# A change to a kernel

A Trainium2 kernel in raw Bass for eight cores. Each change is traced through the code before it is run; then its result is given, and at the end why.

## The inputs

From the reference program:

~~~python
kernel_name = 'mk_recurrent_d1_jaxref_1024_ae3cca'
def setup_inputs(seed: int = 0):
    np.random.seed(seed)
    _w = jnp.asarray
    def _L0_attn_setup():
        import jax, jax.numpy as jnp
        import numpy as np
        B_SZ, L, H, P = (4, 4096, 1024, 1024)
        R_MIN, R_MAX, MAX_PHASE = (0.0, 1.0, 6.28)
        key = jax.random.key(seed)
        ks = jax.random.split(key, 8)
        inputs = jax.random.normal(ks[0], (B_SZ, L, H), dtype=jnp.float32)
        u1 = jax.random.uniform(ks[1], (P,))
        nu = -0.5 * jnp.log(u1 * (R_MAX ** 2 - R_MIN ** 2) + R_MIN ** 2)
        nu_log = jnp.log(nu)
        u2 = jax.random.uniform(ks[2], (P,))
        theta_log = jnp.log(MAX_PHASE * u2)
        B_re = jax.random.normal(ks[3], (P, H)) * jnp.sqrt(0.5 / P)
        B_im = jax.random.normal(ks[4], (P, H)) * jnp.sqrt(0.5 / P)
        C_re = jax.random.normal(ks[5], (H, P)) * jnp.sqrt(1.0 / H)
        C_im = jax.random.normal(ks[6], (H, P)) * jnp.sqrt(1.0 / H)
        D = jax.random.normal(ks[7], (H,))
        diag_lambda = jnp.exp(-jnp.exp(nu_log) + 1j * jnp.exp(theta_log))
        gamma_log = jnp.log(jnp.sqrt(1.0 - jnp.abs(diag_lambda) ** 2))
        return {'inputs': inputs, 'nu_log': nu_log.astype(jnp.float32), 'theta_log': theta_log.astype(jnp.float32), 'B_re': B_re.astype(jnp.float32), 'B_im': B_im.astype(jnp.float32), 'C_re': C_re.astype(jnp.float32), 'C_im': C_im.astype(jnp.float32), 'D': D.astype(jnp.float32), 'gamma_log': gamma_log.astype(jnp.float32)}
    _L0_attn_in = _L0_attn_setup()
    def _L0_ffn_setup():
        import jax, jax.numpy as jnp
        import numpy as np
        HIDDEN = 1024
        INTER = 4096
        key = jax.random.key(seed)
        k1, k2, k3, k4, k5 = jax.random.split(key, 5)
        hidden_states = jax.random.normal(k1, (4, 2048, HIDDEN), dtype=jnp.float32)
        W1 = jax.random.normal(k2, (HIDDEN, INTER), dtype=jnp.float32) * (1.0 / np.sqrt(HIDDEN))
        b1 = jax.random.normal(k3, (INTER,), dtype=jnp.float32) * 0.02
        W2 = jax.random.normal(k4, (INTER, HIDDEN), dtype=jnp.float32) * (1.0 / np.sqrt(INTER))
        b2 = jax.random.normal(k5, (HIDDEN,), dtype=jnp.float32) * 0.02
        return {'hidden_states': hidden_states, 'W1': W1, 'b1': b1, 'W2': W2, 'b2': b2}
    _L0_ffn_in = _L0_ffn_setup()
    _d = {
        "L0_attn_inputs": _L0_attn_in["inputs"],
        "L0_attn_nu_log": _L0_attn_in["nu_log"],
        "L0_attn_theta_log": _L0_attn_in["theta_log"],
        "L0_attn_B_re": _L0_attn_in["B_re"],
        "L0_attn_B_im": _L0_attn_in["B_im"],
        "L0_attn_C_re": _L0_attn_in["C_re"],
        "L0_attn_C_im": _L0_attn_in["C_im"],
        "L0_attn_D": _L0_attn_in["D"],
        "L0_attn_gamma_log": _L0_attn_in["gamma_log"],
        "L0_ffn_W1": _L0_ffn_in["W1"],
        "L0_ffn_b1": _L0_ffn_in["b1"],
        "L0_ffn_W2": _L0_ffn_in["W2"],
        "L0_ffn_b2": _L0_ffn_in["b2"],
    }
    _x0 = _d["L0_attn_inputs"]
    _d["L0_attn_inputs"] = jax.random.normal(jax.random.fold_in(jax.random.key(seed), 1), (8, 8192, 1024), dtype=_x0.dtype)
    del _x0
    return _d
~~~

## The kernel

This version passes the check below. Parts that the changes do not touch are left out, as marked.

~~~python
import numpy as np
from contextlib import ExitStack
import concourse.bass as bass
import concourse.mybir as mybir
from concourse.bass_utils import run_bass_kernel_spmd
F32 = mybir.dt.float32
BF16 = mybir.dt.bfloat16
AF = mybir.ActivationFunctionType
ALU = mybir.AluOpType
H = 1024
I = 4096
T = 8192
N = 512
# ... lines 14 to 16 left out
TB = N // 128
EPS = 1e-5
# ... lines 19 to 21 left out
K0 = 2
ORDER = []
for _i in range(4):
    ORDER += [("B", _i), ("W1", 2 * _i), ("W1", 2 * _i + 1)]
FIRST = (ORDER + [("W2", _i) for _i in range(4)] + [("C", 0), ("C", 1)]
         + [("W2", _i) for _i in range(4, 8)] + [("C", 2), ("C", 3)])
NCH = len(FIRST)
PLACE = {c: i for i, c in enumerate(FIRST)}
# ... lines 30 to 36 stand in the diff
N_ALL = len(STEPS)
INDEX = {c: n for n, c in enumerate(STEPS)}
SLOTS = 6
GATE_SLOT = 6
SLOT, BEFORE = [], []
_free, _last = [0, 1, 2, GATE_SLOT], {}
for _n in range(N_ALL):
    if _n == N_COPY:
# ... lines 45 to 51 stand in the diff
    BEFORE.append(_last.get(_s))
    _last[_s] = _n
CASTS, LOADS, KEEPS, ORIGS = [], [], [], []
for _n in range(N_ALL):
    _b = BEFORE[_n]
    _c, _l, _k, _o = (CASTS[_b], LOADS[_b], KEEPS[_b], ORIGS[_b]) if _b is not None else (0, 0, 0, 0)
    CASTS.append(_c + (_n < NCH))
# ... lines 59 to 65 stand in the diff
OUTS = [(0, 0, 0), (0, 0, 1), (1, 1, 0), (1, 1, 1), (1, 0, 0), (1, 0, 1), (0, 1, 0), (0, 1, 1)]
P0, P1, P2, P3 = (4, 5), (6, 7), (0, 1), (2, 3)
OUT_BANK = [P0[0], P0[1], P2[0], P2[1], P3[0], P3[1], P1[0], P1[1]]
def build_program():
    nc = bass.Bass("TRN2", target_bir_lowering=False)
    x_d = nc.dram_tensor("x", [T, H], F32, kind="ExternalInput")
# ... lines 72 to 75 left out
    out_d = nc.dram_tensor("out", [T, H], F32, kind="ExternalOutput")
# ... lines 77 to 81 left out
    def sem(name):
        return es.enter_context(nc.semaphore(name))
# ... lines 84 to 92 left out
    xt = [sb(f"xt{i}", [128, TB * H], F32) for i in range(2)]
# ... lines 94 to 104 left out
    lnp = sb("lnp", [128, 16], F32)
    lnf = sb("lnf", [128, 16], F32)
    gmv = sb("gmv", [128, 8], F32)
    ident = sb("ident", [128, 128], BF16)
    vv = [vx[:, 2 * i * N:2 * (i + 1) * N] for i in range(4)]
    xn = vx
# ... lines 111 to 114 left out
    slots = ring + [gg.bitcast(BF16)]
    xT_of = [xT, ring[3]]
    xsr_of = [xsr, ring[4]]
    xsi_of = [xsi, ring[5]]
    xn_first = [vx, ring[4]]
    PS = es.enter_context(nc.psum_tensor("PS", [128, 4096], F32))
    def bk(b, n=1):
        return PS[:, b * 512:(b + n) * 512]
    d_par = sem("d_par")
    d_rows = sem("d_rows")
    d_x0 = [sem(f"d_x0_{i}") for i in range(TB)]
    d_x = [sem(f"d_x{i}") for i in range(2)]
    d_cast = [sem(f"d_cast{i}") for i in range(SLOTS + 1)]
    d_w = [sem(f"d_w{i}") for i in range(SLOTS)]
    d_keep = [sem(f"d_keep{i}") for i in range(SLOTS + 1)]
    d_sum = [sem(f"d_sum{i}") for i in range(SLOTS)]
# ... lines 131 to 136 stand in the diff
    t_p2 = sem("t_p2")
    t_w2 = sem("t_w2")
# ... lines 139 to 145 left out
    a_vv = sem("a_vv")
    a_h1 = sem("a_h1")
    a_sqrt = sem("a_sqrt")
    a_norm = sem("a_norm")
# ... lines 150 to 156 left out
    v_eps = sem("v_eps")
    v_ln = sem("v_ln")
# ... lines 159 to 162 left out
    v_out = sem("v_out")
    v_m5 = sem("v_m5")
    v_s = sem("v_s")
    v_piece = sem("v_piece")
# ... lines 167 to 170 left out
    c512 = ab[:, 16:24]
    sdp = ab[:, 32:48]
# ... lines 173 to 179 stand in the diff
    def xt_half(k, h):
        return bass.AP(xt[k % 2], h * 512, [[TB * H, 128], [H, TB], [1, 512]])
    def consumed(n):
# ... lines 183 to 189 stand in the diff
                return (t_p2, 4 * (i // 4) + i % 4 + 1) if i % 4 < 3 else (t_w2, 2 * i + 2)
            return (t_p2, 2 * i + 4) if i % 2 == 0 else (t_c, 4 * i + 4)
        kk = k - K0
        if kind == "B":
            return t_bu, 8 * k + 2 * i + 2
# ... lines 195 to 204 left out
    def landed(n):
        if n < NCH:
            return d_cast[SLOT[n]], 16 * CASTS[n]
        return d_w[SLOT[n]], 16 * LOADS[n]
    def kept(n):
        if n >= N_COPY:
# ... lines 211 to 217 stand in the diff
        if kind == "W2":
# ... lines 219 to 222 left out
    def blocks_in(n, loc, count):
        at, step = block_place(*STEPS[n][1:])
        return bass.AP(wt_d.ap().tensor, at + loc * step, [[4096, 128], [step, count], [1, 1024]])
# ... lines 226 to 233 left out
    def piece_rows(t, j):
        g, s, tb = j // 8, (j % 8) // 4, j % 4
        return bass.AP(t.ap().tensor, (s * N + tb * 128) * H + g * 256,
                       [[H, 128], [512, 2], [1, 256]])
    def piece_tile(j):
        if j in (4, 5):
            return yy[:, (j - 4) * 512:(j - 3) * 512]
        if j < 8:
            return vxf[:, (j % 6) * 512:(j % 6 + 1) * 512]
        return xt[1][:, (j - 8) * 512:(j - 7) * 512]
    def halves(ap):
        return ap.rearrange("p (a b) -> p a b", a=2)
    def ended(k, bank):
        if k < K0:
            return 8 + bank + 1
# ... lines 249 to 255 stand in the diff
                if BEFORE[n] < NCH:
                    eng.wait_ge(*kept(BEFORE[n]))
        def keep(n):
            eng.wait_ge(*landed(n))
# ... lines 260 to 272 stand in the diff
            if kind in ("V2", "VC"):
                src, made_of = fast_source(kind, i)
                for c in made_of:
                    eng.wait_ge(*kept(INDEX[(0,) + c]))
            else:
                src = copy_of((kind, i))
                eng.wait_ge(*kept(INDEX[(0, kind, i)]))
            eng.dma_start(ring[SLOT[n]][:, :], src).then_inc(d_w[SLOT[n]], 16)
        for tb in range(TB):
            eng.dma_start(xt[0][:, tb * H:(tb + 1) * H],
                          bass.AP(x_d.ap().tensor, tb * 128 * H, [[H, 128], [1, H]])
                          ).then_inc(d_x0[tb], 16)
# ... lines 285 to 311 stand in the diff
                eng.dma_start(out_rows(k - 1, 0), xt_half(k - 1, 0)).then_inc(d_out[0], 16)
            if c == 7 and k > K0:
                eng.wait_ge(v_out, 8 * k)
                eng.dma_start(out_rows(k - 1, 1), xt_half(k - 1, 1)).then_inc(d_out[1], 16)
# ... lines 316 to 322 stand in the diff
                eng.dma_start(xt[(k + 1) % 2][:, :], x_rows(k + 1)
                              ).then_inc(d_x[(k + 1) % 2], 16)
        k = NSTEP - 1
        for j, (b, h, q) in enumerate(OUTS):
            tb = 2 * b + q
            eng.wait_ge(v_out, 8 * k + j + 1)
            eng.dma_start(bass.AP(out_d.ap().tensor, (k * N + tb * 128) * H + h * 512,
                                  [[H, 128], [1, 512]]),
                          xt[k % 2][:, tb * H + h * 512:tb * H + (h + 1) * 512]
                          ).then_inc(d_out[h], 16)
        eng.wait_ge(d_rows, 32)
# ... lines 334 to 340 stand in the diff
                eng.wait_ge(t_w1, 64)
            if BEFORE[n] is not None:
                eng.wait_ge(*consumed(BEFORE[n]))
                eng.wait_ge(*kept(BEFORE[n]))
            eng.dma_start(slots[SLOT[n]][:, :],
# ... lines 346 to 381 stand in the diff
            eng.wait_ge(*landed(n))
            return slots[SLOT[n]]
        def transposes(k, c):
            b = xT_bank(k, c)
            src = xn_first[k] if k < K0 else xn
            if k >= K0:
                if c >= 2:
                    eng.wait_ge(a_xT, 8 * k + c - 1)
                else:
                    eng.wait_ge(v_c, ended(k - 1, b))
# ... lines 392 to 398 stand in the diff
                                  ident[:, :], start=True, stop=True)
            inst.then_inc(t_xT, 1)
        def bu_first():
            w = chunk(0, "B", 0)
            for c in range(4):
                transposes(0, c)
            for kc in range(CH):
                eng.wait_ge(a_xT, kc + 1)
                for comp in range(2):
                    inst = eng.matmul(bk(comp), w[:, comp * 1024 + kc * 128:
# ... lines 409 to 413 left out
            inst.then_inc(t_bu, 1)
        def bu_of(w, mi, p, right):
            for comp in range(2):
                for kc in range(CH):
                    o = mi * 2048 + comp * 1024 + kc * 128
                    inst = eng.matmul(bk(2 * (p % 2) + comp), w[:, o:o + 128],
                                      right[:, kc * N:(kc + 1) * N],
                                      start=(kc == 0), stop=(kc == CH - 1))
            inst.then_inc(t_bu, 1)
        def h1_of(w, ml, p, right):
            for kc in range(CH):
                o = ml * 1024 + kc * 128
                inst = eng.matmul(bk(4 + p % 4), w[:, o:o + 128],
                                  right[:, kc * N:(kc + 1) * N],
# ... lines 428 to 441 stand in the diff
                eng.wait_ge(a_h1, p - 3)
# ... lines 443 to 456 stand in the diff
            bu_pair(0, 1)
# ... lines 458 to 464 stand in the diff
                    for s in range(2):
                        for ml in range(4):
                            w1_pair(s, ch, ml)
            eng.wait_ge(a_vv, 16)
            eng.wait_ge(a_h1, 64)
# ... lines 470 to 472 left out
        def w2_pair(g):
            for q in range(4):
                w = chunk(0, "W2", 4 * g + q)
                for s in range(2):
                    for tb in range(TB):
                        b = 4 * s + tb
                        if q == 0 and g == 1:
# ... lines 480 to 486 stand in the diff
                if q < 3:
                    inst.then_inc(t_p2, 1)
        def cx_pair(g):
            if g == 0:
                eng.wait_ge(v_xs, 16)
            for q in range(2):
                w = chunk(0, "C", 2 * g + q)
                for s in range(2):
                    for tb in range(TB):
                        b = 4 * s + tb
                        if q == 0:
                            eng.wait_ge(v_f, 8 * g + b + 1)
# ... lines 499 to 505 stand in the diff
                            inst.then_inc(t_c, 1)
                        if (g, q, s) == (1, 1, 1):
                            if tb == 0:
                                eng.wait_ge(a_norm, TB * (K0 + 1))
                            transposes(K0, 2 * tb)
                            transposes(K0, 2 * tb + 1)
                if q == 0:
                    inst.then_inc(t_p2, 1)
        def bu(k, i):
            w = chunk(k, "B", i)
            for mi in range(2):
                m = 2 * i + mi
                if m >= 2:
                    eng.wait_ge(a_vv, 8 * k + m - 1)
# ... lines 520 to 522 left out
        def w1(k, i):
            w = chunk(k, "W1", i)
            for ml in range(4):
                mi = 4 * i + ml
                if mi >= 4:
                    eng.wait_ge(a_h1, 32 * k + mi - 3)
                else:
                    eng.wait_ge(v_c, ended(k - 1, 4 + mi))
# ... lines 531 to 537 left out
        def w2_fast(k):
            kk = k - K0
            def block(p, q, half, w, left, bank, start):
                for jl in range(8):
                    inst = eng.matmul(bk(bank), left(8 * half + jl, q),
# ... lines 543 to 545 left out
                if half == 0 and q == 1:
                    inst.then_inc(t_vc, 1)
                return inst
            for half in range(2):
                w = chunk(k, "V2", 2 * M1 + half)
                for q in range(2):
                    eng.wait_ge(a_h1, 32 * k + 29 + q)
                    inst = block(M1, q, half, w, lambda j, q: a11(h1, 0, j, q), P0[q], True)
                    if half == 1:
                        inst.then_inc(t_m1, 1)
            for half in range(2):
                w = chunk(k, "V2", 2 * M2 + half)
                for q in range(2):
                    eng.wait_ge(a_h1, 32 * (k + 1))
                    eng.wait_ge(a_cp, 12 * kk + q + 1)
                    inst = block(M2, q, half, w, lambda j, q: a11(h1, 16, j, q), P0[q], False)
                    if half == 1:
                        inst.then_inc(t_w2, 1)
            for half in range(2):
                w = chunk(k, "V2", 2 * M5 + half)
                for q in range(2):
                    eng.wait_ge(v_s, 16 * kk + q + 1)
                    eng.wait_ge(a_vv, 8 * (k + 1))
                    inst = block(M5, q, half, w, lambda j, q: xT[:, q * 2048 + j * 128:
                                                                 q * 2048 + j * 128 + 128],
                                 P3[q], True)
                    if half == 1:
                        inst.then_inc(t_m5, 1)
            for half in range(2):
                w = chunk(k, "V2", 2 * M6 + half)
                for q in range(2):
                    eng.wait_ge(v_s, 16 * kk + 4 + q + 1)
                    inst = block(M6, q, half, w, lambda j, q: a11(h1, 0, j, q), P1[q], False)
                    if half == 1:
                        inst.then_inc(t_m6, 1)
            for half in range(2):
                w = chunk(k, "V2", 2 * M7 + half)
                for q in range(2):
                    eng.wait_ge(a_cp, 12 * kk + 2 + q + 1)
                    inst = block(M7, q, half, w, lambda j, q: a21(h1, 0, j, q), P2[q], False)
                    if half == 1:
                        inst.then_inc(t_w2, 1)
            for half in range(2):
                w = chunk(k, "V2", 2 * M4 + half)
                for q in range(2):
                    eng.wait_ge(a_cp, 12 * kk + 4 + q + 1)
                    inst = block(M4, q, half, w, lambda j, q: a21(h1, 16, j, q), P3[q], False)
                    if half == 1:
                        inst.then_inc(t_w2, 1)
            for half in range(2):
                w = chunk(k, "V2", 2 * M3 + half)
                for q in range(2):
                    eng.wait_ge(v_s, 16 * kk + 6 + q + 1)
                    inst = block(M3, q, half, w, lambda j, q: a11(h1, 16, j, q), P1[q], False)
                    if half == 1:
                        inst.then_inc(t_w2, 1)
        def c_fast(k):
            kk = k - K0
            def block(q, w, left, bank, start):
                for j in range(CH):
                    inst = eng.matmul(bk(bank), left(j, q), columns(w, j),
# ... lines 607 to 609 left out
            def next_tokens(c):
                if k + 1 < NSTEP:
                    if c == 0:
                        eng.wait_ge(a_norm, TB * (k + 2))
# ... lines 614 to 652 left out
        eng.wait_ge(a_norm, TB)
# ... lines 654 to 677 left out
    def gg_fast(j):
# ... lines 679 to 681 left out
        return bass.AP(h1f, (8 * (1 - b) + 4 * q) * 256, [[8192, 128], [256, 4], [1, 128]])
    def m5_view(q):
        return bass.AP(h1f, (24 + 4 * q) * 256 + 128, [[8192, 128], [256, 4], [1, 128]])
    def quarters(ap):
# ... lines 686 to 697 stand in the diff
                    eng.wait_ge(d_op[j], 16)
            for tb in range(TB):
                o = 8 * (k % 2) + tb
# ... lines 701 to 718 stand in the diff
            if k == K0 and c == 0:
                eng.wait_ge(v_out, 8)
            if k > K0 and c == 0:
                eng.wait_ge(v_f, 8 * k)
            dst = xT_of[k] if k < K0 else xT
            eng.activation(dst[:, c * N:(c + 1) * N], bk(xT_bank(k, c)), AF.Identity
                           ).then_inc(a_xT, 1)
        def evict_vv(k, m):
            eng.wait_ge(t_bu, 8 * k + m + 1)
            if 8 * k + m >= 4:
                eng.wait_ge(v_u, 8 * k + m - 3)
            eng.activation(vv[m % 4], bk(2 * (m % 2), 2), AF.Identity,
                           scale=gam_t[:, m:m + 1]).then_inc(a_vv, 1)
        def evict_h1(k, mi):
            eng.wait_ge(t_w1, 32 * k + mi + 1)
            if k == K0 and mi == 16:
                eng.wait_ge(v_out, 16)
            if k > K0 and mi in (0, 4, 8, 12):
                eng.wait_ge(v_out, 8 * (k - 1) + {0: 3, 4: 4, 8: 7, 12: 8}[mi])
            eng.activation(h1[:, mi * N:(mi + 1) * N], bk(4 + mi % 4), AF.Relu,
                           bias=b1[:, mi:mi + 1]).then_inc(a_h1, 1)
        def evict_pair_vv(p):
            m = FIRST_BU[p][1]
            eng.wait_ge(t_bu, p + 1)
            if p >= 4:
                eng.wait_ge(v_u, p - 3)
            eng.activation(vv[p % 4], bk(2 * (p % 2), 2), AF.Identity,
                           scale=gam_t[:, m:m + 1]).then_inc(a_vv, 1)
        def evict_pair_h1(p):
            s, mi = FIRST_H1[p]
            eng.wait_ge(t_w1, p + 1)
            if s == 1:
                eng.wait_ge(a_norm, 2 * TB)
# ... lines 752 to 757 stand in the diff
            elif j < 6:
                eng.wait_ge(v_xs, 16)
            elif j < 8:
                eng.wait_ge(d_op[j - 6], 16)
            else:
                eng.wait_ge(t_w2, 16)
            eng.dma_start(halves(piece_tile(j)), piece_rows(x_d, j)).then_inc(d_xp[j % 8], 16)
# ... lines 765 to 768 left out
        def skip_pair(j):
            p = 8 * ((j % 8) // 4) + j % 4
            if j == 0:
                eng.wait_ge(v_xs, 16)
            if j >= 4:
                eng.wait_ge(v_out, j - 3)
            eng.wait_ge(d_xp[j % 8], 16 * (j // 8 + 1))
            eng.activation(pq[:, (j % 4) * 512:(j % 4 + 1) * 512], piece_tile(j), AF.Identity,
                           scale=lnf[:, p:p + 1], bias=lnf[:, p + 4:p + 5]).then_inc(a_d, 1)
        def first_pass():
            for c in range(CH):
# ... lines 780 to 817 stand in the diff
                gate_pair(j)
            for j in range(8, 16):
                load_piece(j)
            for j in range(8, 13):
                skip_pair(j)
# ... lines 823 to 829 left out
        def copy(src, dst):
            eng.activation(bk(dst), bk(src), AF.Identity).then_inc(a_cp, 1)
# ... lines 832 to 835 left out
        def skip_norm(k, j):
# ... lines 837 to 842 left out
            else:
                eng.wait_ge(v_out, 8 * k + j - 4 + 1)
# ... lines 845 to 847 left out
        def w2_fast(k):
            kk = k - K0
            eng.wait_ge(a_h1, 32 * (k + 1))
# ... lines 851 to 857 left out
            eng.wait_ge(a_vv, 8 * (k + 1))
# ... lines 859 to 873 left out
        def c_fast(k):
# ... lines 875 to 883 left out
            for q in range(2):
                eng.wait_ge(t_m5, 4 * kk + 2 + q + 1)
                eng.activation(m5_view(q), quarters(bk(P3[q])), AF.Identity).then_inc(a_m5, 1)
# ... lines 887 to 904 left out
        eng.wait_ge(a_tab, 1)
# ... lines 906 to 919 stand in the diff
        first_pass()
        for k in range(K0, NSTEP):
            for i in range(4):
                evict_vv(k, 2 * i)
                evict_vv(k, 2 * i + 1)
                for ml in range(8):
# ... lines 926 to 928 left out
    def vector_program(eng):
        count = {}
        def mark(inst, sem_=v_seq):
            count[sem_.name] = count.get(sem_.name, 0) + 1
            inst.then_inc(sem_, 1)
            return sem_, count[sem_.name]
        def view(t, off, dims):
            return bass.AP(t, off, dims)
        def mv(tb):
            return gmv[:, 2 * tb:2 * tb + 2]
        def ln_stats(k):
            eng.wait_ge(*x_landed(k))
            for tb in range(TB):
                for j in range(2):
                    done = mark(eng.bn_stats(st[:, tb * 12 + 6 * j:tb * 12 + 6 * j + 6],
                                             xt[k % 2][:, tb * H + 512 * j:tb * H + 512 * j + 512]))
            o = 8 * (k % 2)
            eng.wait_ge(*done)
# ... lines 947 to 978 stand in the diff
            rnd = tiny8[:, :]
            eng.wait_ge(a_tab, 4)
            t = mark(eng.tensor_scalar(rnd, th, 1.0 / TWO_PI, None, ALU.mult))
            eng.wait_ge(*t)
            t = mark(eng.tensor_scalar(rnd, rnd, RND_M, -RND_M, ALU.add, ALU.add))
# ... lines 984 to 1037 left out
        def state(m, p, xr, xi):
# ... lines 1039 to 1046 left out
            eng.wait_ge(a_vv, p + 1)
# ... lines 1048 to 1061 left out
            e_s = view(yy, 2 * N - 1, [[2 * N, 128], [-N, 2]])
            t = mark(eng.tensor_tensor(tiny[:, :], e_s, sdp[:, 2 * m:2 * m + 2], ALU.mult))
            q = mark(eng.tensor_tensor(p1, y3, cc, ALU.mult))
            eng.wait_ge(*t)
            mark(eng.scalar_tensor_tensor(carry[:, 2 * m:2 * m + 2], e, c512[:, m:m + 1], tiny[:, :],
# ... lines 1067 to 1073 stand in the diff
            mark(eng.tensor_tensor(xr[:, m * N:(m + 1) * N], P1[:, 0:N], P2[:, 0:N], ALU.subtract))
            t = mark(eng.scalar_tensor_tensor(xi[:, m * N:(m + 1) * N], P1[:, N:], -1.0, P2[:, N:],
                                              ALU.mult, ALU.subtract), v_xs)
# ... lines 1077 to 1079 left out
        def skip_pair(j):
            d = pq[:, (j % 4) * 512:(j % 4 + 1) * 512]
            if j == 0:
                eng.wait_ge(d_rows, 32)
            eng.wait_ge(a_d, j + 1)
            t = mark(eng.tensor_tensor(halves(d), halves(d), row_half(d_rep, j), ALU.mult))
            eng.wait_ge(*t)
        def gate_pair(j):
            if j == 0:
                eng.wait_ge(*kept(max(n for n in range(NCH) if SLOT[n] == GATE_SLOT)))
# ... lines 1090 to 1092 left out
        def combine_pair(j):
# ... lines 1094 to 1096 left out
            t = mark(eng.tensor_tensor(d, d, bk(j % 8), ALU.add), v_c)
            eng.wait_ge(*t)
            eng.wait_ge(a_g, j + 1)
            t = mark(eng.tensor_tensor(d, d, gate_tile(j), ALU.mult))
            eng.wait_ge(*t)
# ... lines 1102 to 1108 stand in the diff
            eng.wait_ge(*t)
            t = mark(eng.tensor_tensor(b12, b22, b12, ALU.subtract))
            eng.wait_ge(*t)
            t = mark(eng.tensor_tensor(b22, b22, b11, ALU.subtract))
            eng.wait_ge(*t)
            mark(eng.tensor_tensor(b21, b21, b22, ALU.subtract), v_piece)
        def tiles(t, row, off, n):
            return view(t, off, [[row, 128], [N, n], [1, 128]])
        def h_sums_early(k):
            eng.wait_ge(a_h1, 32 * (k + 1))
# ... lines 1119 to 1190 left out
        def combine_fast(k, j):
# ... lines 1192 to 1205 left out
            t = mark(eng.tensor_tensor(quarters(d), quarters(d), gate_view(j), ALU.mult))
            eng.wait_ge(*t)
            t = mark(eng.tensor_tensor(x, x, d, ALU.add), v_out)
            eng.wait_ge(*t)
        def gate_view(j):
# ... lines 1211 to 1228 stand in the diff
            sums(16)
            for j in range(4):
                combine_pair(j)
                skip_pair(j + 4)
# ... lines 1233 to 1252 left out
        def step_end_fast(k):
# ... lines 1254 to 1287 left out
            combine_fast(k, 6)
# ... lines 1289 to 1303 stand in the diff
            for m in range(CH):
# ... lines 1305 to 1314 left out
def lay_out(B_re, B_im, C_re, C_im, W1, W2):
# ... lines 1316 to 1324 stand in the diff
           L0_attn_B_im, L0_attn_C_re, L0_attn_C_im, L0_attn_D,
           L0_attn_gamma_log, L0_ffn_W1, L0_ffn_b1, L0_ffn_W2, L0_ffn_b2):
    def f32(a):
        return np.ascontiguousarray(np.asarray(a, dtype=np.float32))
    x = f32(L0_attn_inputs)
    columns = [f32(a).reshape(-1, 128).T for a in
# ... lines 1331 to 1345 left out
~~~

## The check

Each version is built for the chip and then run in the instruction-level simulator with its race detector on. The run must end, and the outputs must be finite and agree with the reference within bounds. A version can fail by a data race, a semaphore race, a deadlock, NaN or inf, wrong values, a read of memory that it has not written, or a refusal by the build. The simulator fills memory that was never written with NaN and refuses most reads of bytes that still belong to an earlier tile. The race detector takes semaphore waits and drains, with what follows from them, as order. Queue order serves between TensorE's matmuls and transposes, except in the row-tile case below; on another engine it does not order a compute instruction's write after an earlier compute instruction's read, whatever the distance. It also counts as data races, when nothing orders them, two engines on one PSUM bank and 32-partition quadrant, reads included; two matmuls from different row tiles of one tiling mode into one bank and quadrant; and two Pool instructions in which different Q7 cores both read or both write the same 16 partitions, the cores being counted from each operand's start partition. A wait on an engine's compute instruction covers its earlier compute instructions. Most reads of SBUF or PSUM bytes last written under another tensor's name are refused, padding included.

## Change 1, to the kernel above

~~~diff
--- before.py
+++ after.py
@@ -30,7 +30,7 @@
 N_COPY = len(ORDER)
 PRODUCTS = ["b11", "b21", "t1", "t2", "t3", "t4", "b22"]
 M1, M2, M5, M6, M7, M4, M3 = range(7)
-LOC = {"b11": 0, "b21": 1, "b22": 2, "t1": 3, "t4": 4, "t3": 5, "t2": 6}
+LOC = {"b11": 0, "b21": 1, "b22": 2, "t1": 3, "t4": 4, "t2": 5, "t3": 6}
 FAST_ORDER = ORDER + [("V2", _i) for _i in range(14)] + [("VC", _i) for _i in range(7)]
 STEPS = [(0, kind, i) for kind, i in FIRST] + [(k, kind, i) for k in range(K0, NSTEP)
                                                for kind, i in FAST_ORDER]
@@ -45,7 +45,7 @@
         _free.remove(GATE_SLOT)
         _free.append(3)
     if _n == NCH:
-        _free += [4, 5]
+        _free[3:3] = [4, 5]
     _s = _free.pop(0)
     _free.append(_s)
     SLOT.append(_s)
@@ -59,7 +59,8 @@
     LOADS.append(_l + (_n >= NCH))
     KEEPS.append(_k + (_n < N_COPY))
     ORIGS.append(_o + (N_COPY <= _n < NCH))
-FIRST_BU = [(s, 2 * i + mi) for i in range(4) for s in range(2) for mi in range(2)]
+FIRST_BU = ([(s, m) for s in range(2) for m in range(4)]
+            + [(s, 2 * i + mi) for i in range(2, 4) for s in range(2) for mi in range(2)])
 FIRST_W1 = ([(0, 0), (0, 1), (1, 0), (1, 1)]
             + [(s, ch) for ch in range(2, 8) for s in range(2)])
 FIRST_H1 = [(s, 4 * ch + ml) for s, ch in FIRST_W1 for ml in range(4)]
@@ -131,6 +132,7 @@
     d_orig = [sem(f"d_orig{i}") for i in range(SLOTS)]
     d_xp = [sem(f"d_xp{i}") for i in range(8)]
     d_op = [sem(f"d_op{i}") for i in range(8)]
+    d_oq = [sem(f"d_oq{i}") for i in range(8)]
     d_out = [sem(f"d_out{i}") for i in range(2)]
     t_bu = sem("t_bu")
     t_w1 = sem("t_w1")
@@ -173,7 +175,7 @@
     def x_rows(k):
         return bass.AP(x_d.ap().tensor, k * N * H, [[H, 128], [128 * H, TB], [1, H]])
     def x_landed(k):
-        return d_x[k % 2], 16 * ((k + 1) // 2)
+        return d_x[k % 2], 16 * (k // 2)
     def out_rows(k, h):
         return bass.AP(out_d.ap().tensor, k * N * H + h * 512,
                        [[H, 128], [128 * H, TB], [1, 512]])
@@ -183,7 +185,7 @@
         k, kind, i = STEPS[n]
         if n < NCH:
             if kind == "B":
-                return t_bu, 4 * i + 4
+                return t_bu, 6 + 2 * i if i < 2 else 4 * i + 4
             if kind == "W1":
                 return t_w1, 12 + 4 * i if i < 2 else 8 * i + 8
             if kind == "W2":
@@ -211,7 +213,7 @@
             return d_sum[SLOT[n]], 16 * ORIGS[n]
         return d_keep[SLOT[n]], 16 * KEEPS[n]
     def orig_kept(n):
-        return d_orig[SLOT[n]], 32 * ORIGS[n]
+        return d_orig[SLOT[n]], 16 * ORIGS[n]
     def copy_of(c):
         return bass.AP(wb_d.ap().tensor, PLACE[c] * 128 * 4096, [[4096, 128], [1, 4096]])
     def block_place(kind, i):
@@ -249,7 +251,7 @@
         return 8 * k + OUT_BANK.index(bank) + 1
     def sync_program(eng):
         def slot_free(n):
-            if n == NCH + 4:
+            if n == NCH + 3:
                 eng.wait_ge(t_c, 16)
             if BEFORE[n] is not None:
                 eng.wait_ge(*consumed(BEFORE[n]))
@@ -260,13 +262,12 @@
             eng.dma_start(copy_of(STEPS[n][1:]), slots[SLOT[n]][:, :]).then_inc(d_keep[SLOT[n]], 16)
         def keep_blocks(n):
             eng.wait_ge(*landed(n))
-            eng.dma_start(blocks_in(n, 0, 2), slots[SLOT[n]][:, 0:2048].rearrange(
-                "p (a b) -> p a b", a=2)).then_inc(d_orig[SLOT[n]], 16)
-            eng.dma_start(blocks_in(n, 2, 1), slots[SLOT[n]][:, 3072:4096].rearrange(
-                "p (a b) -> p a b", a=1)).then_inc(d_orig[SLOT[n]], 16)
-        def store_piece(j):
-            eng.wait_ge(v_out, j + 1)
-            eng.dma_start(piece_rows(out_d, j), halves(piece_tile(j))).then_inc(d_op[j % 8], 16)
+            eng.dma_start(blocks_in(n, 0, 3), slots[SLOT[n]][:, 0:3072].rearrange(
+                "p (a b) -> p a b", a=3)).then_inc(d_orig[SLOT[n]], 16)
+        def keep_sums(n):
+            eng.wait_ge(v_piece, n - N_COPY + 1)
+            eng.dma_start(blocks_in(n, 3, 4), slots[SLOT[n]][:, :].rearrange(
+                "p (a b) -> p a b", a=4)).then_inc(d_sum[SLOT[n]], 16)
         def load(n):
             k, kind, i = STEPS[n]
             slot_free(n)
@@ -285,27 +286,42 @@
             if tb == 0:
                 eng.dma_start(par[:, :], par_d.ap()).then_inc(d_par, 16)
         eng.wait_ge(*landed(0))
-        eng.dma_start(xt[1][:, :], x_rows(1)).then_inc(d_x[1], 16)
-        eng.wait_ge(d_x[1], 16)
+        for tb in range(TB):
+            eng.dma_start(xt[1][:, tb * H:(tb + 1) * H],
+                          bass.AP(x_d.ap().tensor, (N + tb * 128) * H, [[H, 128], [1, H]])
+                          ).then_inc(d_x0[tb], 16)
+        eng.wait_ge(*landed(3))
         for n in range(N_COPY):
             keep(n)
-        for n in range(N_COPY, 19):
+        for n in range(N_COPY, N_COPY + 4):
             keep_blocks(n)
-        for j in range(8):
-            store_piece(j)
-        keep_blocks(19)
-        keep_blocks(20)
+        keep_sums(12)
+        keep_sums(13)
+        keep_blocks(16)
+        keep_sums(14)
+        keep_blocks(17)
+        for n in (15, 16, 17):
+            keep_sums(n)
+            keep_blocks(n + 3)
+        keep_sums(18)
         eng.wait_ge(t_p2, 6)
         eng.dma_start(xt[0][:, :], x_rows(2)).then_inc(d_x[0], 16)
         keep_blocks(21)
+        keep_sums(19)
         keep_blocks(22)
+        keep_sums(20)
         keep_blocks(23)
-        for n in range(NCH, N_ALL):
+        keep_sums(21)
+        load(24)
+        load(25)
+        keep_sums(22)
+        load(26)
+        load(27)
+        load(28)
+        keep_sums(23)
+        for n in range(NCH + 5, N_ALL):
             k, kind, i = STEPS[n]
             c = n - INDEX[(k, "B", 0)]
-            if n == NCH + 2:
-                for j in range(8, 16):
-                    store_piece(j)
             load(n)
             if c == 6 and k > K0:
                 eng.wait_ge(v_out, 8 * (k - 1) + 6)
@@ -316,7 +332,7 @@
             if c == 9 and k < NSTEP - 1:
                 if k == K0:
                     for j in range(8):
-                        eng.wait_ge(d_op[j], 32)
+                        eng.wait_ge(d_oq[j], 16)
                 else:
                     for h in range(2):
                         eng.wait_ge(d_out[h], 16 * (k - K0))
@@ -334,7 +350,8 @@
         for h in range(2):
             eng.wait_ge(d_out[h], 16 * (NSTEP - 1 - K0 + TB))
         for j in range(8):
-            eng.wait_ge(d_op[j], 32)
+            eng.wait_ge(d_op[j], 16)
+            eng.wait_ge(d_oq[j], 16)
     def gpsimd_program(eng):
         def cast(n):
             if n == N_COPY + 3:
@@ -346,36 +363,34 @@
                           bass.AP(w_d.ap().tensor, PLACE[STEPS[n][1:]] * 128 * 4096,
                                   [[4096, 128], [1, 4096]])
                           ).then_inc(d_cast[SLOT[n]], 16)
-        def keep_sums(n):
-            eng.wait_ge(v_piece, n - N_COPY + 1)
-            eng.dma_start(blocks_in(n, 3, 4), slots[SLOT[n]][:, :].rearrange(
-                "p (a b) -> p a b", a=4)).then_inc(d_sum[SLOT[n]], 16)
+        def store_piece(j):
+            eng.wait_ge(v_out, j + 1)
+            eng.dma_start(piece_rows(out_d, j), halves(piece_tile(j))).then_inc(d_oq[j % 8], 16)
         eng.memset(pq[:, 0:128], 1.0).then_inc(p_id, 1)
         eng.wait_ge(p_id, 1)
         eng.affine_select(pq[:, 128:256], pq[:, 0:128], [[1, 128]], ALU.is_equal, 0.0,
                           base=0, channel_multiplier=-1).then_inc(p_id, 1)
         eng.wait_ge(d_x0[1], 16)
-        for n in range(16):
-            if n == 2:
-                eng.wait_ge(d_x[1], 16)
+        for n in range(NCH):
+            if n == 3:
+                eng.wait_ge(d_x0[TB - 1], 32)
             cast(n)
             if n == 8:
                 for dst, src in ((d_rep, dv_d), (b2_rep, b2_d)):
                     eng.dma_start(dst[:, :], bass.AP(src.ap().tensor, 0, [[0, 128], [1, H]])
                                   ).then_inc(d_rows, 16)
-        for n in range(12, 20):
-            keep_sums(n)
-            cast(n + 4)
-        for n in range(20, 24):
-            keep_sums(n)
+        for j in range(8, 16):
+            store_piece(j)
     def xT_bank(k, c):
         if k > K0:
             return P0[c % 2]
         if k == K0:
             return P2[c % 2]
-        return c % 4 + (4 if k == 0 else 0)
+        return c % 4 + 4
     def columns(w, j):
         return bass.AP(w, j * 256, [[4096, 128], [2048, 2], [1, 256]])
+    def first_columns(w, j):
+        return bass.AP(w, j * 256, [[4096, 128], [3072 if j < 4 else 1024, 2], [1, 256]])
     def tensor_program(eng):
         def chunk(k, kind, i):
             n = INDEX[(k, kind, i)]
@@ -392,7 +407,7 @@
             elif c >= 4:
                 eng.wait_ge(a_xT, 8 * k + c - 3)
             elif k == 1:
-                eng.wait_ge(a_vv, 2)
+                eng.wait_ge(a_h1, 5 + c)
             for tb in range(TB):
                 inst = eng.matmul(bk(b)[:, tb * 128:(tb + 1) * 128],
                                   src[:, tb * H + c * 128:tb * H + (c + 1) * 128],
@@ -428,14 +443,14 @@
                                   start=(kc == 0), stop=(kc == CH - 1))
             inst.then_inc(t_w1, 1)
         def bu_pair(i, s):
-            w = chunk(0, "B", i)
             for mi in range(2):
-                p = 4 * i + 2 * s + mi
-                if p == 0:
-                    continue
-                if p >= 2:
-                    eng.wait_ge(a_vv, p - 1)
-                bu_of(w, mi, p, xT_of[s])
+                bu_one(s, 2 * i + mi)
+        def bu_one(s, m):
+            p = FIRST_BU.index((s, m))
+            w = chunk(0, "B", m // 2)
+            if p >= 2:
+                eng.wait_ge(a_vv, p - 1)
+            bu_of(w, m % 2, p, xT_of[s])
         def w1_pair(s, i, ml):
             p = FIRST_H1.index((s, 4 * i + ml))
             if p >= 4:
@@ -443,14 +458,15 @@
             h1_of(chunk(0, "W1", i), ml, p, xT_of[s])
         def first_pass():
             bu_first()
-            bu_pair(0, 0)
+            bu_one(0, 1)
             for i in range(2):
                 for ml in range(4):
-                    if (i, ml) == (1, 3):
-                        eng.wait_ge(a_norm, 2 * TB)
-                        for c in range(4):
-                            transposes(1, c)
                     w1_pair(0, i, ml)
+            bu_one(0, 2)
+            eng.wait_ge(a_norm, 2 * TB)
+            for c in range(4):
+                transposes(1, c)
+            bu_one(0, 3)
             for c in range(4, CH):
                 transposes(1, c)
             eng.wait_ge(a_xT, 16)
@@ -458,7 +474,12 @@
             for i in range(2):
                 for ml in range(4):
                     w1_pair(1, i, ml)
-            for i in range(1, 4):
+            bu_pair(1, 1)
+            for ch in (2, 3):
+                for s in range(2):
+                    for ml in range(4):
+                        w1_pair(s, ch, ml)
+            for i in range(2, 4):
                 bu_pair(i, 0)
                 bu_pair(i, 1)
                 for ch in (2 * i, 2 * i + 1):
@@ -480,7 +501,7 @@
                             eng.wait_ge(v_c, b + 1)
                         for j in range(8):
                             inst = eng.matmul(bk(b), h1_tile(s, 4 * q + j % 4 + 16 * (j // 4), tb),
-                                              columns(w, j), start=(q == 0 and j == 0),
+                                              first_columns(w, j), start=(q == 0 and j == 0),
                                               stop=(q == 3 and j == 7), skip_group_check=True)
                         if q == 3:
                             inst.then_inc(t_w2, 1)
@@ -499,7 +520,7 @@
                         for j in range(8):
                             xs = (xsr_of if j < 4 else xsi_of)[s]
                             o = (4 * q + j % 4) * N + tb * 128
-                            inst = eng.matmul(bk(b), xs[:, o:o + 128], columns(w, j),
+                            inst = eng.matmul(bk(b), xs[:, o:o + 128], first_columns(w, j),
                                               start=(q == 0 and j == 0),
                                               stop=(q == 1 and j == 7), skip_group_check=True)
                         if q == 1:
@@ -686,12 +707,11 @@
         return ap.rearrange("p (a b) -> p a b", a=4)
     def scalar_program(eng):
         def ln_root(k):
-            eng.wait_ge(v_eps, k + TB)
-            t = lnf if k < K0 else lnp
-            eng.activation(t[:, 8 * (k % 2):8 * (k % 2) + 4], t[:, 8 * (k % 2):8 * (k % 2) + 4],
-                           AF.Sqrt).then_inc(a_sqrt, 1)
+            o = 8 * (k % 2)
+            eng.wait_ge(v_eps, k - K0 + 1 + 2 * TB)
+            eng.activation(lnp[:, o:o + 4], lnp[:, o:o + 4], AF.Sqrt).then_inc(a_sqrt, 1)
         def norm(k):
-            eng.wait_ge(v_ln, k + TB)
+            eng.wait_ge(v_ln, k - K0 + 1 + 2 * TB)
             eng.wait_ge(v_u, 8 * k)
             if k == K0:
                 for j in (2, 3, 6, 7):
@@ -701,18 +721,15 @@
                 eng.activation(xn[:, tb * H:(tb + 1) * H], xt[k % 2][:, tb * H:(tb + 1) * H],
                                AF.Identity, scale=lnp[:, o:o + 1], bias=lnp[:, o + 4:o + 5]
                                ).then_inc(a_norm, 1)
-        def second_norm(tb):
-            eng.wait_ge(v_ln, 1 + TB)
-            eng.activation(xn_first[1][:, tb * H:(tb + 1) * H], xt[1][:, tb * H:(tb + 1) * H],
-                           AF.Identity, scale=lnf[:, 8 + tb:9 + tb], bias=lnf[:, 12 + tb:13 + tb]
-                           ).then_inc(a_norm, 1)
-        def first_root(tb):
-            eng.wait_ge(v_eps, tb + 1)
-            eng.activation(lnf[:, tb:tb + 1], lnf[:, tb:tb + 1], AF.Sqrt).then_inc(a_sqrt, 1)
-        def first_norm(tb):
-            eng.wait_ge(v_ln, tb + 1)
-            eng.activation(xn[:, tb * H:(tb + 1) * H], xt[0][:, tb * H:(tb + 1) * H],
-                           AF.Identity, scale=lnf[:, tb:tb + 1], bias=lnf[:, tb + 4:tb + 5]
+        def first_root(s, tb):
+            o = 8 * s + tb
+            eng.wait_ge(v_eps, s * TB + tb + 1)
+            eng.activation(lnf[:, o:o + 1], lnf[:, o:o + 1], AF.Sqrt).then_inc(a_sqrt, 1)
+        def first_norm(s, tb):
+            o = 8 * s + tb
+            eng.wait_ge(v_ln, s * TB + tb + 1)
+            eng.activation(xn_first[s][:, tb * H:(tb + 1) * H], xt[s][:, tb * H:(tb + 1) * H],
+                           AF.Identity, scale=lnf[:, o:o + 1], bias=lnf[:, o + 4:o + 5]
                            ).then_inc(a_norm, 1)
         def evict_xT(k, c):
             eng.wait_ge(t_xT, 8 * k + c + 1)
@@ -752,6 +769,9 @@
             t, o = h1_columns(s, mi)
             eng.activation(t[:, o:o + N], bk(4 + p % 4), AF.Relu,
                            bias=b1[:, mi:mi + 1]).then_inc(a_h1, 1)
+        def store_piece(j):
+            eng.wait_ge(v_out, j + 1)
+            eng.dma_start(piece_rows(out_d, j), halves(piece_tile(j))).then_inc(d_op[j % 8], 16)
         def load_piece(j):
             if j < 4:
                 eng.wait_ge(v_u, 16)
@@ -780,38 +800,49 @@
                 evict_xT(0, c)
             evict_pair_vv(0)
             evict_pair_vv(1)
-            for p in range(6):
+            for p in range(4):
                 evict_pair_h1(p)
-            ln_root(1)
-            second_norm(0)
-            second_norm(1)
-            evict_pair_h1(6)
-            second_norm(2)
-            second_norm(3)
+            for tb in range(TB):
+                evict_pair_h1(4 + tb)
+                first_root(1, tb)
+                if tb:
+                    first_norm(1, tb - 1)
+            evict_pair_vv(2)
+            first_norm(1, TB - 1)
             for c in range(4):
                 evict_xT(1, c)
-            evict_pair_h1(7)
+            evict_pair_vv(3)
             for c in range(4, CH):
                 evict_xT(1, c)
-            for i in range(4):
+            evict_pair_vv(4)
+            evict_pair_vv(5)
+            for p in range(8, 16):
+                evict_pair_h1(p)
+            evict_pair_vv(6)
+            evict_pair_vv(7)
+            for p in range(16, 32):
+                evict_pair_h1(p)
+            for i in range(2, 4):
                 for p in range(4 * i, 4 * i + 4):
-                    if p >= 2:
-                        evict_pair_vv(p)
+                    evict_pair_vv(p)
                 for p in range(16 * i, 16 * i + 16):
-                    if p >= 8:
-                        evict_pair_h1(p)
+                    evict_pair_h1(p)
             for j in range(6):
                 load_piece(j)
             for j in range(4):
                 skip_pair(j)
             for j in range(8):
                 gate_pair(j)
-            skip_pair(4)
-            skip_pair(5)
-            load_piece(6)
-            load_piece(7)
-            skip_pair(6)
-            skip_pair(7)
+            for j in range(2):
+                store_piece(j)
+                skip_pair(4 + j)
+            for j in range(2):
+                load_piece(6 + j)
+                store_piece(2 + j)
+            for j in range(2):
+                skip_pair(6 + j)
+            for j in range(4, 8):
+                store_piece(j)
             ln_root(K0)
             norm(K0)
             for j in range(8, 16):
@@ -906,14 +937,14 @@
         eng.activation(r_tab, nu, AF.Exp, scale=-1.0).then_inc(a_tab, 1)
         eng.activation(gam_t, gam, AF.Exp).then_inc(a_tab, 1)
         eng.activation(th, th, AF.Exp).then_inc(a_tab, 1)
-        first_root(0)
-        first_root(1)
-        first_norm(0)
-        first_root(2)
-        first_norm(1)
-        first_root(3)
-        first_norm(2)
-        first_norm(3)
+        first_root(0, 0)
+        first_root(0, 1)
+        first_norm(0, 0)
+        first_root(0, 2)
+        first_norm(0, 1)
+        first_root(0, 3)
+        first_norm(0, 2)
+        first_norm(0, 3)
         eng.wait_ge(v_tab, 3)
         eng.activation(lad[:, 8:16], ab[:, 48:56], AF.Sin).then_inc(a_tab, 1)
         eng.activation(lad[:, 0:8], ab[:, 56:64], AF.Sin).then_inc(a_tab, 1)
@@ -947,32 +978,31 @@
             for tb in range(TB):
                 agg = mark(eng.bn_aggr(mv(tb), st[:, tb * 12:tb * 12 + 12]))
             eng.wait_ge(*agg)
-            mark(eng.tensor_scalar((lnf if k < K0 else lnp)[:, o:o + 4],
-                                   view(gmv, 1, [[8, 128], [2, 4]]), EPS, None, ALU.add), v_eps)
+            mark(eng.tensor_scalar(lnp[:, o:o + 4], view(gmv, 1, [[8, 128], [2, 4]]), EPS, None, ALU.add), v_eps)
         def ln_finish(k):
             o = 8 * (k % 2)
-            p = lnf if k < K0 else lnp
-            eng.wait_ge(a_sqrt, k + TB)
-            t = mark(eng.reciprocal(p[:, o:o + 4], p[:, o:o + 4]))
-            eng.wait_ge(*t)
-            mark(eng.scalar_tensor_tensor(p[:, o + 4:o + 8], view(gmv, 0, [[8, 128], [2, 4]]),
-                                          -1.0, p[:, o:o + 4], ALU.mult, ALU.mult), v_ln)
-        def first_stats(tb):
-            eng.wait_ge(d_x0[tb], 16)
+            eng.wait_ge(a_sqrt, k - K0 + 1 + 2 * TB)
+            t = mark(eng.reciprocal(lnp[:, o:o + 4], lnp[:, o:o + 4]))
+            eng.wait_ge(*t)
+            mark(eng.scalar_tensor_tensor(lnp[:, o + 4:o + 8], view(gmv, 0, [[8, 128], [2, 4]]),
+                                          -1.0, lnp[:, o:o + 4], ALU.mult, ALU.mult), v_ln)
+        def first_stats(s, tb):
+            eng.wait_ge(d_x0[tb], 16 * (s + 1))
             for j in range(2):
                 t = mark(eng.bn_stats(st[:, tb * 12 + 6 * j:tb * 12 + 6 * j + 6],
-                                      xt[0][:, tb * H + 512 * j:tb * H + 512 * j + 512]))
+                                      xt[s][:, tb * H + 512 * j:tb * H + 512 * j + 512]))
             eng.wait_ge(*t)
             t = mark(eng.bn_aggr(mv(tb), st[:, tb * 12:tb * 12 + 12]))
             eng.wait_ge(*t)
-            mark(eng.tensor_scalar(lnf[:, tb:tb + 1], gmv[:, 2 * tb + 1:2 * tb + 2], EPS, None,
-                                   ALU.add), v_eps)
-        def first_finish(tb):
-            eng.wait_ge(a_sqrt, tb + 1)
-            t = mark(eng.reciprocal(lnf[:, tb:tb + 1], lnf[:, tb:tb + 1]))
-            eng.wait_ge(*t)
-            mark(eng.scalar_tensor_tensor(lnf[:, tb + 4:tb + 5], gmv[:, 2 * tb:2 * tb + 1],
-                                          -1.0, lnf[:, tb:tb + 1], ALU.mult, ALU.mult), v_ln)
+            mark(eng.tensor_scalar(lnf[:, 8 * s + tb:8 * s + tb + 1],
+                                   gmv[:, 2 * tb + 1:2 * tb + 2], EPS, None, ALU.add), v_eps)
+        def first_finish(s, tb):
+            o = 8 * s + tb
+            eng.wait_ge(a_sqrt, s * TB + tb + 1)
+            t = mark(eng.reciprocal(lnf[:, o:o + 1], lnf[:, o:o + 1]))
+            eng.wait_ge(*t)
+            mark(eng.scalar_tensor_tensor(lnf[:, o + 4:o + 5], gmv[:, 2 * tb:2 * tb + 1],
+                                          -1.0, lnf[:, o:o + 1], ALU.mult, ALU.mult), v_ln)
         def angles():
             wrap = ab[:, 48:56]
             cw = ab[:, 56:64]
@@ -1067,7 +1097,7 @@
                                           ALU.mult, ALU.add))
             q = mark(eng.tensor_tensor(p2, ys, ss, ALU.mult))
             eng.wait_ge(*q)
-            if p == 2:
+            if p == 4:
                 eng.wait_ge(t_xT, 16)
             if p >= 16 and m == 0:
                 eng.wait_ge(t_c, p)
@@ -1102,7 +1132,7 @@
             t = mark(eng.tensor_tensor(x, x, d, ALU.add), v_out)
             eng.wait_ge(*t)
         def sums(n):
-            b11, b21, b12, b22 = [slots[SLOT[n]][:, j * 1024:(j + 1) * 1024] for j in range(4)]
+            b11, b21, b22, b12 = [slots[SLOT[n]][:, j * 1024:(j + 1) * 1024] for j in range(4)]
             eng.wait_ge(*consumed(n))
             eng.wait_ge(*orig_kept(n))
             t = mark(eng.tensor_tensor(b11, b12, b11, ALU.subtract))
@@ -1211,18 +1241,21 @@
             g = gg_fast(j)
             return g if OUTS[j][1] == 1 else quarters(g)
         def first_pass():
-            ln_stats(1)
             tables_high(0)
-            ln_finish(1)
+            first_stats(1, 0)
+            for tb in range(1, TB):
+                first_stats(1, tb)
+                first_finish(1, tb - 1)
+            first_finish(1, TB - 1)
             for p, (s, m) in enumerate(FIRST_BU):
                 state(m, p, xsr_of[s], xsi_of[s])
                 if p == 1:
                     tables_high(4)
             sums(12)
             sums(13)
-            sums(14)
             for j in range(4):
                 skip_pair(j)
+            sums(14)
             for j in range(8):
                 gate_pair(j)
             sums(15)
@@ -1289,15 +1322,15 @@
             combine_fast(k, 7)
         eng.wait_ge(p_id, 2)
         mark(eng.tensor_copy(ident[:, :], pq[:, 128:256]), v_tab)
-        first_stats(0)
-        first_stats(1)
-        first_finish(0)
-        first_stats(2)
-        first_finish(1)
-        first_stats(3)
-        first_finish(2)
+        first_stats(0, 0)
+        first_stats(0, 1)
+        first_finish(0, 0)
+        first_stats(0, 2)
+        first_finish(0, 1)
+        first_stats(0, 3)
+        first_finish(0, 2)
         angles()
-        first_finish(3)
+        first_finish(0, 3)
         tables()
         first_pass()
         for k in range(K0, NSTEP):
@@ -1316,9 +1349,11 @@
     b = np.stack([B_re, B_im]).reshape(2, 4, 2, 128, 8, 128).transpose(1, 5, 2, 0, 4, 3)
     b = b.reshape(4, 128, 4096)
     w1 = W1.reshape(8, 128, 8, 4, 128).transpose(2, 1, 3, 0, 4).reshape(8, 128, 4096)
-    w2 = W2.reshape(2, 4, 4, 128, 2, 2, 256).transpose(5, 1, 3, 4, 0, 2, 6).reshape(8, 128, 4096)
+    w2 = W2.reshape(2, 4, 4, 128, 2, 2, 256).transpose(5, 1, 3, 4, 0, 2, 6)
+    w2 = np.ascontiguousarray(w2).reshape(8, 128, 4, 1024)[:, :, [0, 1, 3, 2]].reshape(8, 128, 4096)
     c = np.stack([C_re, C_im]).reshape(2, 2, 2, 256, 2, 4, 128)
-    c = c.transpose(2, 4, 6, 1, 0, 5, 3).reshape(4, 128, 4096)
+    c = np.ascontiguousarray(c.transpose(2, 4, 6, 1, 0, 5, 3)).reshape(4, 128, 4, 1024)
+    c = c[:, :, [0, 1, 3, 2]].reshape(4, 128, 4096)
     of = {"B": b, "W1": w1, "W2": w2, "C": c}
     return np.ascontiguousarray(np.stack([of[kind][i] for kind, i in FIRST]))
 def kernel(L0_attn_inputs, L0_attn_nu_log, L0_attn_theta_log, L0_attn_B_re,
~~~

### Trace

1. Hunks in order.
   - LOC swaps t2 and t3. Slots 4 and 5 enter `_free` at index 3. FIRST_BU is reordered. `d_oq` is added.
   - `x_landed` becomes `16 * (k // 2)`. `consumed` for B changes. `orig_kept` counts 16 per chunk.
   - Sync: the t_c guard moves to NCH+3, `keep_blocks` is one DMA, `keep_sums` moves here, xt[1] loads in four parts on `d_x0`, and piece stores leave.
   - GpSimd: stores pieces 8 to 15 on `d_oq` and casts all 24 chunks in one loop.
   - PE: `xT_bank` is c%4+4, `first_columns` is new, and the first pass is reordered.
   - Scalar: per-tb norms for both sequences; `store_piece` 0 to 7 is interleaved with `skip_pair` and `load_piece`.
   - Vector: `first_stats(s, tb)`, the `sums` block order, and `sums(14)` later. Host: blocks 2 and 3 of W2 and C are swapped.

2. Slots by hand.
   - n=0..11 take 0,1,2,6 three times. At 12 the list becomes [0,1,2,3], so 12..23 cycle 0,1,2,3.
   - At 24 it is [0,1,2,4,5,3], so 24→0, 25→1, 26→2, 27→4, 28→5, 29→3.
   - Does the guard sit on the first load into ring[4], which is `xsr_of[1]`? That load is 27 = NCH+3, so `if n == NCH + 3: eng.wait_ge(t_c, 16)` matches. Load 28 into ring[5] follows on the same stream.
   - Loads 24, 25, 26 and 29 replace 20, 21, 22 and 23, and each `keep_sums` is issued before its load.

3. `consumed` for B.
   - FIRST_BU is (0,0..3), (1,0..3), then i=2 and 3. Chunk B0 is last used at (1,1), position 5, so 6 increments; `6 + 2 * i` gives 6.
   - B1 ends at (1,3), position 7, so 8; the formula gives 8. B2 ends at 12, and 4*2+4 is 12. All agree.
   - PE order is bu(0,0), (0,1), eight h1, (0,2), (0,3), then sequence 1's pairs, which matches FIRST_BU.
   - Scalar evicts pairs 0 and 1, then 2 to 7 in that order, with h1 0..7 and 8..15 between and 16..31 after.

4. Block layout.
   - The host order [0,1,3,2] puts b22 third and b12 fourth, as `b11, b21, b22, b12` reads them.
   - `first_columns` has the second column half at 3072 for j<4 (block 3 = b12) and, for j≥4, from 1024+(j-4)*256 plus 1024, which is b22 at 2048. That is right.
   - `keep_blocks` sends columns 0:3072 as b11, b21, b22 to LOC 0, 1, 2.
   - `sums` overwrites b11 only after `orig_kept`, 16 per chunk, matching the single DMA. That closes it.

5. Transposes of sequence 1 use banks 4..7.
   - `eng.wait_ge(a_h1, 5 + c)` for c=0..3 requires h1 evictions 5..8, which held banks 4..7 in order.
   - Scalar evicts h1 4..7 before the transposes are evicted, and `a_norm` 8 is reached after `evict_pair_vv(2)`. PE issues `bu_one(0, 2)` before waiting on `a_norm`, so the two sides meet.

6. `d_x0` now carries two DMAs per tb.
   - Vector waits `d_x0[tb]` ≥ 16 for s=0 and ≥ 32 for s=1. Before the second group, sync waits only `landed(0)`.
   - The cast behind that follows gpsimd's `eng.wait_ge(d_x0[1], 16)`. That places the first arrival of tb=1 before the second issue.
   - Is there such a chain for tb=0, 2 or 3? No printed wait gives one for tb=2 or 3. The Trainium skill's DMA page says two in-flight DMAs sharing one semaphore can fill a count between them, and that DMAs on one queue are not ordered on completion.
   - A semaphore race is therefore possible here. It needs the first loads to be still outstanding after a whole cast has landed, or a detector that gives no order between DMAs of one queue.

7. `x_landed`: k=2 gives d_x[0] ≥ 16, and the xt[0] load is its first increment. k=3 gives d_x[1] ≥ 16, now also a first increment because xt[1]'s first load left that semaphore. k=4 gives 32. These are consistent.

8. Piece stores on scalar. The new order after the gates expands to:
   - store 0, skip 4, store 1, skip 5;
   - load 6, store 2, load 7, store 3;
   - skip 6, skip 7, then stores 4 to 7.
   
   Each store begins `eng.wait_ge(v_out, j + 1)`, so store 3 holds the scalar stream until v_out is 4.

9. The vector side, printed and unchanged, is `for j in range(4): combine_pair(j); skip_pair(j + 4)`.
   - `combine_pair` marks v_out once, on its final add. Vector's `skip_pair(j)` begins its work with `eng.wait_ge(a_d, j + 1)`.
   - j=0: combine 0 makes v_out 1. Scalar passes store 0 and skip 4 (v_out ≥ 1), and a_d becomes 5. Vector's skip 4 needs 5 and passes.
   - j=1: v_out 2. Scalar passes store 1 and skip 5, and a_d becomes 6. Vector's skip 5 passes.
   - j=2: v_out 3. Vector then waits a_d ≥ 7 in skip 6.
   - Scalar passes load 6 (d_op[0] ≥ 16 from store 0), store 2 (v_out ≥ 3) and load 7 (d_op[1]). It reaches store 3, which waits v_out ≥ 4.

10. Can either wait be met elsewhere?
    - v_out 4 comes from `combine_pair(3)`, which vector issues only after skip 6.
    - The seventh a_d comes from scalar's `skip_pair(6)`, placed after store 3 on the same stream.
    - No other engine increments a_d or v_out in the printed lines. Lines 1094 to 1096 are left out, but one v_out per pair is what `skip_pair`'s `j - 3` and the later wait for 8 rely on.
    - In the old order the stores stood on sync, so scalar reached skip 6 with v_out 3 and the loop went round. The new order closes a cycle: vector waits for scalar's skip 6, and scalar waits for vector's combine 3.

11. Remaining places.
    - GpSimd's stores 8 to 15 come after all casts, and sync waits `d_oq` before reloading xt[1]; the counts match.
    - The final waits, `d_op` 16 and `d_oq` 16, match one store each.

12. Weighing. The cycle of steps 9 and 10 is met on every schedule: two in-order streams each hold the increment that the other needs. The shared `d_x0` of step 6 comes earlier in the run but is only possible, and depends on how DMA order is credited. The forecast is that the run stops with scalar at v_out ≥ 4 and vector at a_d ≥ 7, with a semaphore race as the second possibility.

Verdict before the run: it deadlocks (chance of passing: 3 in 100).

### Result

The version failed with a semaphore race.

~~~text
SemaphoreRace: SP (I-137) increments semaphore 104:d_x0_2 from 16 to 32 and is not ordered after DVE (I-5630)'s wait for it >= 16, which can be met by SP (I-132) (incremented it to 16) and also by this update: on hardware the wait may pass after either.
~~~

## Trying a fix

Step 6 found this: SP's I-137 is the xt[1] load for tb=2, and DVE's I-5630 is the wait in first_stats(0, 2). Separate d_x1 semaphores cover all four tb. The cycle of steps 9 and 10 is mended too, by putting skip 6 before store 3.

~~~diff
--- before.py
+++ after.py
@@ -125,4 +125,5 @@
     d_rows = sem("d_rows")
     d_x0 = [sem(f"d_x0_{i}") for i in range(TB)]
+    d_x1 = [sem(f"d_x1_{i}") for i in range(TB)]
     d_x = [sem(f"d_x{i}") for i in range(2)]
     d_cast = [sem(f"d_cast{i}") for i in range(SLOTS + 1)]
@@ -290,5 +291,5 @@
             eng.dma_start(xt[1][:, tb * H:(tb + 1) * H],
                           bass.AP(x_d.ap().tensor, (N + tb * 128) * H, [[H, 128], [1, H]])
-                          ).then_inc(d_x0[tb], 16)
+                          ).then_inc(d_x1[tb], 16)
         eng.wait_ge(*landed(3))
         for n in range(N_COPY):
@@ -374,5 +375,5 @@
         for n in range(NCH):
             if n == 3:
-                eng.wait_ge(d_x0[TB - 1], 32)
+                eng.wait_ge(d_x1[TB - 1], 16)
             cast(n)
             if n == 8:
@@ -839,6 +840,6 @@
             for j in range(2):
                 load_piece(6 + j)
+            for j in range(2):
                 store_piece(2 + j)
-            for j in range(2):
                 skip_pair(6 + j)
             for j in range(4, 8):
@@ -988,5 +989,5 @@
                                           -1.0, lnp[:, o:o + 4], ALU.mult, ALU.mult), v_ln)
         def first_stats(s, tb):
-            eng.wait_ge(d_x0[tb], 16 * (s + 1))
+            eng.wait_ge((d_x1 if s else d_x0)[tb], 16)
             for j in range(2):
                 t = mark(eng.bn_stats(st[:, tb * 12 + 6 * j:tb * 12 + 6 * j + 6],
~~~

Each d_x0 and d_x1 semaphore now receives one increment of 16, so no later load can meet an earlier wait. Store 2 and skip 6 need v_out 3, store 3 and skip 7 need 4, so the pair loop advances. Stores 4 to 7 wait for v_out 8, which needs no later scalar work. Four more semaphores should fit. Left-out lines and the reordered first pass remain the risk. Chance of passing: 77 in 100.

The patched version passed the check.

The pass bears out separate semaphores for the two groups of loads; it was not run on a chip. It cures the race without a new wait and keeps the whole change, at the price of four semaphores. The swap against the cycle was not tested alone, so neither the cycle nor its mend is proven. "Stores 4 to 7 wait for v_out 8" is false for three: they wait for 5 to 8. "Needs no later scalar work" rests partly on left-out lines.

## Why change 1 failed

The rule behind the message decides, of which the message names the first half: an update that could also meet a wait for at least a count has to be ordered after that wait, or after the increments which that wait counted. The Trainium skill's DMA page gives the reason, asking for one semaphore per in-flight slot. Before the change, xt[1] loaded on `d_x[1]`, apart from xt[0]'s four.

A chip could be harmed: the count may be reached with part of xt[0] still stale, as that page observed in another program. For this kernel, that was not run.

The trace in hindsight. Step 6 found the cause, and step 12 misplaced it. Step 6 said the race "needs the first loads to be still outstanding after a whole cast has landed, or a detector that gives no order between DMAs of one queue". The first half is a condition for harm on a chip; the checker asks only whether an order exists. The second half is settled for these two loads by the message: both are SP's, and standing on one queue did not order the second increment after the wait or after the first increment. So "only possible" in step 12 was wrong: the unordered pair is reported at the loads, long before the pieces.

The cycle in steps 9 and 10 stands on the printed lines, but the failing run stopped at the race and showed no deadlock. The patched version puts `skip_pair(6 + j)` straight after `store_piece(2 + j)`, which on those lines removes it.

To carry over. When a change puts a second DMA on a semaphore that another engine still waits on at a lower count, look for a wait that orders the first arrival or that waiter before the second issue. If none is printed, rank it as a reported race, ahead of any later deadlock.
